# Splitting the activation quantise, transpose and down-projection hand-off into halves for the last two FFN token tiles

A Trainium2 kernel in raw Bass, reviewed for correctness before it was run.

## The reference

~~~python
import numpy as np
import jax
import jax.numpy as jnp
def _softmax(x, axis=-1):
    return jax.nn.softmax(x, axis=axis)
def _gelu(x):
    return jax.nn.gelu(x, approximate=True)
def _silu(x):
    return jax.nn.silu(x)
def _sigmoid(x):
    return jax.nn.sigmoid(x)
def _layernorm(x, axis=-1, eps=1e-05):
    m = jnp.mean(x, axis=axis, keepdims=True)
    v = jnp.var(x, axis=axis, keepdims=True)
    return (x - m) / jnp.sqrt(v + eps)
def _scatter_add(tgt, idx, src, axis=0):
    return tgt.at[idx].add(src)
def _segment_sum(src, seg, n):
    return jax.ops.segment_sum(src, seg, n)
kernel_name = 'mk_xattn_ffn_d1_seqx_r4_d64875'
def setup_inputs(seed: int=0):
    np.random.seed(seed)
    _w = jnp.asarray
    def _rec_inputs():
        import jax
        import jax.numpy as jnp
        _rk = jax.random.key(seed)
        x = -0.000125 + 0.9999 * jax.random.normal(jax.random.fold_in(_rk, 1), (8, 256, 512), jnp.float32)
        _lenS = 256 - jax.random.randint(jax.random.fold_in(_rk, 7), (8,), 0, max(1, 256 // 4) + 1, jnp.int32)
        _lenS2 = 256 - jax.random.randint(jax.random.fold_in(_rk, 8), (8,), 0, max(1, 256 // 4) + 1, jnp.int32)
        _ctx_2048P = jax.random.normal(jax.random.fold_in(_rk, 11), (8, 16, 512), jnp.float32)
        _ctx_2048c = jax.random.dirichlet(jax.random.fold_in(_rk, 511), 0.3 * jnp.ones((16,), jnp.float32), (8, 256))
        _ctx_2048t = jnp.einsum('bsk,bkd->bsd', _ctx_2048c, _ctx_2048P)
        _ctx_2048t = _ctx_2048t * jax.lax.rsqrt(jnp.mean(jnp.square(_ctx_2048t)) + 1e-12) * 0.953939
        ctx_2048 = -1.52775e-05 + 0.999936 * (_ctx_2048t + 0.3 * jax.random.normal(jax.random.fold_in(_rk, 611), (8, 256, 512), jnp.float32))
        _validS = jnp.arange(256)[None, :] < _lenS[:, None]
        _validS2 = jnp.arange(256)[None, :] < _lenS2[:, None]
        _causal = jnp.tril(jnp.ones((256, 256), dtype=bool))
        mask_BxS2_ff1 = jnp.where(jnp.ones((8, 256), dtype=bool), 1.0, 0.0).astype(jnp.float32)
        return (x, ctx_2048, mask_BxS2_ff1)
    x, ctx_2048, mask_BxS2_ff1 = _rec_inputs()
    def _L0_xattn_setup():
        import jax, jax.numpy as jnp
        import numpy as np
        H = 512
        NH = 16
        HD = H // NH
        FD = 64
        key = jax.random.key(seed)
        ks = jax.random.split(key, 12)
        B, S = (4, 1024)
        s = 1.0 / np.sqrt(H)
        sf = 1.0 / np.sqrt(HD)
        return {'query': jax.random.normal(ks[0], (B, S, H), jnp.float32), 'key': jax.random.normal(ks[1], (B, S, H), jnp.float32), 'value': jax.random.normal(ks[2], (B, S, H), jnp.float32), 'attention_mask': jnp.ones((B, S), jnp.float32), 'Wq': jax.random.normal(ks[3], (H, H), jnp.float32) * s, 'bq': jnp.zeros((H,), jnp.float32), 'Wk': jax.random.normal(ks[4], (H, H), jnp.float32) * s, 'bk': jnp.zeros((H,), jnp.float32), 'Wv': jax.random.normal(ks[5], (H, H), jnp.float32) * s, 'bv': jnp.zeros((H,), jnp.float32), 'Wqf': jax.random.normal(ks[6], (FD, HD), jnp.float32) * sf, 'Wkf': jax.random.normal(ks[7], (FD, HD), jnp.float32) * sf, 'Wo': jax.random.normal(ks[8], (H, H), jnp.float32) * s, 'bo': jnp.zeros((H,), jnp.float32)}
    _L0_xattn_all = _L0_xattn_setup()
    _L0_xattn_in = {k: v for k, v in _L0_xattn_all.items() if k in ('Wq', 'bq', 'Wk', 'bk', 'Wv', 'bv', 'Wqf', 'Wkf', 'Wo', 'bo')}
    del _L0_xattn_all
    def _L0_ffn_setup():
        import jax, jax.numpy as jnp
        import numpy as np
        EPS = 1e-05
        LN_EPS = 1e-06
        def activation_quant(x):
            scale = 127.0 / jnp.clip(jnp.max(jnp.abs(x), axis=-1, keepdims=True), EPS, None)
            return jnp.clip(jnp.round(x * scale), -128.0, 127.0) / scale
        def weight_quant(w):
            scale = 1.0 / jnp.clip(jnp.mean(jnp.abs(w)), EPS, None)
            return jnp.clip(jnp.round(w * scale), -1.0, 1.0) / scale
        def bit_linear(x, w):
            xq = x + jax.lax.stop_gradient(activation_quant(x) - x)
            wq = w + jax.lax.stop_gradient(weight_quant(w) - w)
            return jnp.einsum('bsh,oh->bso', xq, wq)
        def subln(x, g):
            var = jnp.mean(jnp.square(x), axis=-1, keepdims=True)
            return x * jax.lax.rsqrt(var + LN_EPS) * g
        key = jax.random.key(seed)
        k1, k2, k3, k4 = jax.random.split(key, 4)
        H, I = (512, 2048)
        B, S = (4, 512)
        return {'x': jax.random.normal(k1, (B, S, H), dtype=jnp.float32), 'w_gate': jax.random.normal(k2, (I, H), dtype=jnp.float32) * 0.02, 'w_up': jax.random.normal(k3, (I, H), dtype=jnp.float32) * 0.02, 'w_down': jax.random.normal(k4, (H, I), dtype=jnp.float32) * 0.02, 'subln_weight': jnp.ones((I,), dtype=jnp.float32)}
    _L0_ffn_all = _L0_ffn_setup()
    _L0_ffn_in = {k: v for k, v in _L0_ffn_all.items() if k in ('w_gate', 'w_up', 'w_down', 'subln_weight')}
    del _L0_ffn_all
    return {'x': x, 'ctx_2048': ctx_2048, 'mask_BxS2_ff1': mask_BxS2_ff1, 'L0_xattn_Wq': _L0_xattn_in['Wq'], 'L0_xattn_bq': _L0_xattn_in['bq'], 'L0_xattn_Wk': _L0_xattn_in['Wk'], 'L0_xattn_bk': _L0_xattn_in['bk'], 'L0_xattn_Wv': _L0_xattn_in['Wv'], 'L0_xattn_bv': _L0_xattn_in['bv'], 'L0_xattn_Wqf': _L0_xattn_in['Wqf'], 'L0_xattn_Wkf': _L0_xattn_in['Wkf'], 'L0_xattn_Wo': _L0_xattn_in['Wo'], 'L0_xattn_bo': _L0_xattn_in['bo'], 'L0_ffn_w_gate': _L0_ffn_in['w_gate'], 'L0_ffn_w_up': _L0_ffn_in['w_up'], 'L0_ffn_w_down': _L0_ffn_in['w_down'], 'L0_ffn_subln_weight': _L0_ffn_in['subln_weight']}
def reference(x, ctx_2048, mask_BxS2_ff1, L0_xattn_Wq, L0_xattn_bq, L0_xattn_Wk, L0_xattn_bk, L0_xattn_Wv, L0_xattn_bv, L0_xattn_Wqf, L0_xattn_Wkf, L0_xattn_Wo, L0_xattn_bo, L0_ffn_w_gate, L0_ffn_w_up, L0_ffn_w_down, L0_ffn_subln_weight):
    import jax
    import jax.numpy as jnp
    def _L0_xattn_ref(query, key, value, attention_mask, Wq, bq, Wk, bk, Wv, bv, Wqf, Wkf, Wo, bo):
        import jax, jax.numpy as jnp
        import numpy as np
        H = 512
        NH = 16
        HD = H // NH
        FD = 64
        B, Sq, _ = query.shape
        Sk = key.shape[1]
        def heads(x, W, b, S):
            return (x @ W.T + b).reshape(B, S, NH, HD).transpose(0, 2, 1, 3)
        q = heads(query, Wq, bq, Sq)
        k = heads(key, Wk, bk, Sk)
        v = heads(value, Wv, bv, Sk)
        q_prime = jax.nn.relu(jnp.einsum('bhnd,fd->bhnf', q, Wqf))
        k_prime = jax.nn.relu(jnp.einsum('bhnd,fd->bhnf', k, Wkf))
        k_prime = k_prime * attention_mask[:, None, :, None]
        kv = jnp.einsum('bhnf,bhne->bhfe', k_prime, v)
        qkv = jnp.einsum('bhmf,bhfe->bhme', q_prime, kv)
        k_sum = jnp.sum(k_prime, axis=2)
        qk_sum = jnp.einsum('bhmf,bhf->bhm', q_prime, k_sum)[..., None]
        out = qkv / (qk_sum + 1e-08)
        out = out.transpose(0, 2, 1, 3).reshape(B, Sq, H)
        return out @ Wo.T + bo
    def _L0_ffn_ref(x, w_gate, w_up, w_down, subln_weight):
        import jax, jax.numpy as jnp
        import numpy as np
        EPS = 1e-05
        LN_EPS = 1e-06
        def activation_quant(x):
            scale = 127.0 / jnp.clip(jnp.max(jnp.abs(x), axis=-1, keepdims=True), EPS, None)
            return jnp.clip(jnp.round(x * scale), -128.0, 127.0) / scale
        def weight_quant(w):
            scale = 1.0 / jnp.clip(jnp.mean(jnp.abs(w)), EPS, None)
            return jnp.clip(jnp.round(w * scale), -1.0, 1.0) / scale
        def bit_linear(x, w):
            xq = x + jax.lax.stop_gradient(activation_quant(x) - x)
            wq = w + jax.lax.stop_gradient(weight_quant(w) - w)
            return jnp.einsum('bsh,oh->bso', xq, wq)
        def subln(x, g):
            var = jnp.mean(jnp.square(x), axis=-1, keepdims=True)
            return x * jax.lax.rsqrt(var + LN_EPS) * g
        gate = bit_linear(x, w_gate)
        up = bit_linear(x, w_up)
        activated = up * jnp.square(jax.nn.relu(gate))
        activated = subln(activated, subln_weight)
        return bit_linear(activated, w_down)
    x = x + _L0_xattn_ref(_layernorm(x, axis=-1), ctx_2048, ctx_2048, mask_BxS2_ff1, L0_xattn_Wq, L0_xattn_bq, L0_xattn_Wk, L0_xattn_bk, L0_xattn_Wv, L0_xattn_bv, L0_xattn_Wqf, L0_xattn_Wkf, L0_xattn_Wo, L0_xattn_bo)
    x = x + _L0_ffn_ref(_layernorm(x, axis=-1), L0_ffn_w_gate, L0_ffn_w_up, L0_ffn_w_down, L0_ffn_subln_weight)
    return x
_drawn_inputs = setup_inputs
def setup_inputs(seed=0):
    import zlib
    import numpy as np
    out = dict(_drawn_inputs(seed))
    spreads = {'L0_xattn_bq': (0.0, 0.502),
     'L0_xattn_bk': (0.0, 0.502),
     'L0_xattn_bv': (0.0, 0.1),
     'L0_xattn_bo': (0.0, 0.1),
     'L0_ffn_subln_weight': (1.0, 0.2)}
    factors = {}
    for name, (base, spread) in spreads.items():
        noise = np.random.default_rng([zlib.crc32(name.encode()), seed]).standard_normal(out[name].shape)
        drawn = base * np.exp(spread * noise) if base else spread * noise
        out[name] = jnp.asarray(drawn.astype(out[name].dtype))
    for name, factor in factors.items():
        out[name] = (out[name] * factor).astype(out[name].dtype)
    return out
~~~

## The kernel before

This version passed the check below.

Parts that the change does not touch are left out, as marked.

~~~python
from contextlib import ExitStack
import concourse.bass as bass
from concourse import mybir
F32 = mybir.dt.float32
F16 = mybir.dt.float16
BF16 = mybir.dt.bfloat16
I16 = mybir.dt.int16
I16 = mybir.dt.int16
I8 = mybir.dt.int8
ALU = mybir.AluOpType
ACT = mybir.ActivationFunctionType
AX_X = mybir.AxisListType.X
RADD = bass.bass_isa.ReduceOp.add
P = 128
B, S, H = 8, 256, 512
NH, HD, FD, FF = 16, 32, 64, 2048
T = B * S
NT = T // P
GT = 4
G = NT // GT
GN = GT * P
BPG = GN // S
TPB = S // P
KC = H // P
PAIRS = NH // 2
FK = FF // P
NC = 3 * KC
ROUND = 1.5 * 2.0 ** 23
CW = FF // 2
NCH = NC * FF // CW
CPM = NCH // 3
KVW = 2 * HD + 2
XT = 3
STATS2_AT = range(3, 9)
LARGEST2_AT, SCALE2_AT, QUANTISE2_AT, CUBES2_AT = 9, 10, (10, 11), 11
NB = FF // 512
PAIRED = 3
EARLY = 12
LAG = 3
QUAD = P // HD
W_SCALE = 16.0
F_SCALE = 4.0
KV_DOWN = 2.0 ** -8
DEN_SCALE = W_SCALE * F_SCALE * 4.0
LN_EPS, SUB_EPS, CLIP_EPS, DEN_EPS = 1e-5, 1e-6, 1e-5, 1e-8
def units(text):
    return [(u[0], int(u[1:])) for u in text.split()]
TURNS = [
    units(
        "F0 F1 F2 F3 F4 F5 F6 F7 Q0 Q1 S0 S1 S2 S3 "
        "R0 R1 R2 R3 Q2 Q3 K0 V0 R4 R5 R6 R7 K1 K2 "
        "N0 N1 K3 N2 N3 N4 N5 V1 V2 W0 N6 N7 V3 "),
    units(
        "F0 F1 F2 F3 O0 F4 F5 O1 F6 F7 S0 S1 Q0 Q1 "
        "Q2 O2 R0 R1 R2 R3 K0 V0 Q3 S2 S3 K1 R4 R5 "
        "R6 R7 O3 K2 V1 N0 N1 N2 N3 N4 N5 V2 K3 V3 "
        "N6 N7 W0 "),
    units(
# ... lines 59 to 68 left out
LAST_BANKS = {"R0": 0, "R1": 1, "R2": 2, "R3": 3, "R4": 4, "R5": 5, "R6": 6, "R7": 7,
              "N0": 4, "N1": 5, "N2": 6, "N3": 7, "N4": 4, "N5": 5, "N6": 6, "N7": 7,
              "O2": 6, "O3": 7, "P0": 6, "P1": 7, "P2": 6, "P3": 7}
ACT_AFTER = [
# ... lines 73 to 140 left out
DVE_AFTER = [
# ... lines 142 to 181 left out
STAGES = {
# ... lines 183 to 193 left out
PER = {s: sum(1 for u in TURNS[1] if u[0] == s) for s in STAGES}
OWN = [s for s in STAGES if s != "G"]
# ... lines 196 to 221 left out
BANK, BEFORE = lay_out()
# ... lines 223 to 237 left out
def layer_kernel(nc, x, ctxT, maskT, wqT, wkT, wvT, woT, wqfT, wkfT, bqT, bkT, bv, bo, wffn, sublnw, out):
    with ExitStack() as top:
        def keep(name, shape, dt=F32):
            return top.enter_context(nc.sbuf_tensor(name, shape, dt))
        ps = top.enter_context(nc.psum_tensor("ps", [P, 8, 512], F32))
# ... lines 243 to 251 left out
        xqb_ok = top.enter_context(nc.semaphore("xqb_ok"))
        xqT_in = [top.enter_context(nc.semaphore(f"xqT_in_{k}")) for k in range(XT)]
        ln2 = SecondLN(keep, lambda name: top.enter_context(nc.semaphore(name)), xs, xq, xmax)
        layer(nc, ps, xs, tern, area, ln2, wmean, x, ctxT, maskT, wqT, wkT, wvT, woT, wqfT, wkfT,
              bqT, bkT, bv, bo, wffn, xq, xqb, xqT, xqb_ok, xqT_in, xmax, sublnw, out)
def layer(nc, ps, xs, tern, area, ln2, wmean, x, ctxT, maskT, wqT, wkT, wvT, woT, wqfT, wkfT,
          bqT, bkT, bv, bo, wffn, xq, xqb, xqT, xqb_ok, xqT_in, xmax, sublnw, out):
    with ExitStack() as ctx:
        def sb(name, shape, dt=F32):
            return ctx.enter_context(nc.sbuf_tensor(name, shape, dt))
        def sem(name):
            return ctx.enter_context(nc.semaphore(name))
# ... lines 264 to 313 left out
        RAW = NC * FF // 2 // CW
# ... lines 315 to 360 left out
        def normed(n):
            return o32[:, n - 1, :] if n in (1, 2) else xn[:, :]
        def landed(n):
            return 16 * (n // 2 + 1)
        def raw_place(m, j):
            if m == 0:
                return j, 1
            if m == 1:
                return (CPM + j // 2, 1) if j % 2 else (CPM // 2 + j // 2, 2)
            return CPM + j % 4, 2 if j >= CPM // 2 else 3
        SUM_ORDER = ((0, 1, 2, 3, 4, 5, 6, 7), (1, 3, 5, 7, 0, 2, 4, 6), (4, 5, 6, 7, 0, 1, 2, 3))
        def chunk_source(c):
            m, j = divmod(c, CPM)
            if m == 2 and j >= CPM // 2:
                return again[j - CPM // 2]
            return raw[:, raw_place(m, j)[0]]
        R2 = 4
        HALF = FF // 2
        w32 = w16[:, :, :, :].rearrange("p k c n -> p (k c n)").bitcast(F32)
        subln = w32[:, 0:FF]
        relu = w32[:, 2 * FF:2 * FF + 1024].rearrange("p (k n) -> p k n", k=2)
        square = w32[:, 2 * FF + 1024:3 * FF].bitcast(BF16)
        relu2 = qkT[:, :, :, :].rearrange("p k c n -> p (k c n)").bitcast(F32).rearrange("p (k n) -> p k n", k=R2)
        acts = (w32[:, FF:2 * FF], fh[:, :].bitcast(F32))
        actg = (v16[:, :, :, :, :].rearrange("p k t a n -> p (k t a n)").bitcast(F32)[:, 0:FF], fl[:, :].bitcast(F32))
        aq = [b.rearrange("p k n -> p (k n)").bitcast(BF16) for b in (xn2[:, :, :], o2[:, :, :])]
        aqT = [b.bitcast(BF16).rearrange("p c (k n) -> p (c k) n", n=P) for b in (
            ctxh[:, :, :], ctxl[:, :, :], xT[:, 0:KC, :])]
        res = o32
        cube = sb("cube", [P, NT])
        cube2 = sb("cube2", [P, NT])
        down_scale = sb("down_scale", [P, 1])
        k3 = sb("k3", [P, 1])
        ssq, fsd, top = sb("ssq", [P, NT]), sb("sdf", [P, NT]), sb("top", [P, NT])
        qs, dq = sb("qs", [P, NT]), sb("dq", [P, NT])
        amax = sb("amax", [P, NT, 2])
        mx, inv = sb("mx", [P, 1]), sb("inv", [P, 1])
        var, nt, frstd = sb("var", [P, 2]), sb("nt", [P, 2]), sb("rstdf", [P, 2])
        eps = sb("eps", [P, 1])
        subln_in = sem("subln_in")
        G_filled, U_filled, relu_ok, relu2_ok = sem("G_filled"), sem("U_filled"), sem("relu_ok"), sem("relu2_ok")
        acts_ok, actg_ok, ssq_ok = sem("acts_ok"), sem("actg_ok"), sem("ssq_ok")
        cube_ok, sd_ok, qs_ok = sem("cube_ok"), sem("sd_ok"), sem("qs_ok")
        scaled_ok, aq_ok = sem("scaled_ok"), sem("aq_ok")
        D_filled, res_ok = sem("D_filled"), sem("res_ok")
        aqT_in = [sem(f"aqT_in_{k}") for k in range(LAG)]
        last_aqT_in = [sem(f"last_aqT_in_{h}") for h in range(2)]
        out_done = [sem(f"out_done_{k}") for k in range(2)]
        ffn_chain = sem("ffn_chain")
        gate_w = [tern[:, c, :] for c in range(KC)]
        up_w = [tern[:, KC + c, :] for c in range(KC)]
        down_w = tern[:, 2 * KC:3 * KC, :].rearrange("p c (k n) -> p (c k) n", n=H)
        out_dram = out.rearrange("(t p) h -> t p h", p=P)
        def gate_bank(u):
            return ps[:, 2 * (u % PAIRED), :]
        def up_bank(u):
            return ps[:, 2 * (u % PAIRED) + 1, :]
        def down_bank(s):
            return ps[:, 6 + s % 2, :]
        def landed_in(s, ring):
            return 16 * (s // ring + 1)
        block = ctx.enter_context(nc.Block())
        @block.sync
        def _(sp):
            for c in range(KC):
# ... lines 426 to 544 left out
            raw_down_again(0)
            sp.dma_start(subln, sublnw.rearrange("(a n) -> a n", a=1).broadcast_to((P, FF))).then_inc(subln_in, 16)
            raw_down_again(1)
            raw_down_again(2)
            raw_down_again(3)
            turn_o(3, 0)
            turn_o(3, 1)
            turn_o(3, 2)
            turn_o(3, 3)
            def store(t):
                sp.wait_ge(res_ok, t + 1)
                sp.dma_start(out_dram[t], res[:, t % 2, :]).then_inc(out_done[t % 2], 16)
            for s in range(NT + LAG + 1):
                if s > LAG and s != NT:
                    store(s - LAG - 1)
                j = s + 2
                if j < NT:
                    sp.wait_ge(xqb_ok, j + 1)
                    if j >= XT:
                        sp.wait_ge(U_filled, NB * (j - XT + 1))
                    sp.dma_start_transpose(xqT[:, j % XT], xqb[:, j % 2, :]).then_inc(xqT_in[j % XT], 16)
                if s == NT:
                    sp.wait_ge(D_filled, s - LAG)
                    for h in range(2):
                        sp.wait_ge(aq_ok, s + h)
                        sp.dma_start_transpose(aqT[(s - 1) % LAG][:, FK // 2 * h:FK // 2 * h + FK // 2],
                                               aq[(s - 1) % 2][:, HALF * h:HALF * h + HALF])\
                            .then_inc(last_aqT_in[h], 16)
                    store(s - LAG - 1)
                elif 1 <= s < NT:
                    sp.wait_ge(aq_ok, s)
                    if s > LAG:
                        sp.wait_ge(D_filled, s - LAG)
                    sp.dma_start_transpose(aqT[(s - 1) % LAG], aq[(s - 1) % 2])\
                        .then_inc(aqT_in[(s - 1) % LAG], 16)
            for k in range(2):
                sp.wait_ge(out_done[k], 16 * NT // 2)
        @block.gpsimd
        def _(pool):
            nc.gpsimd.memset(featf, 0.0).then_inc(feat_zero, 1)
            nc.gpsimd.memset(magic[:, 0:1], ROUND).then_inc(magic_ok, 1)
            nc.gpsimd.memset(magic[:, 1:2], -ROUND).then_inc(magic_ok, 1)
            nc.gpsimd.memset(zero[:, :], 0.0).then_inc(magic_ok, 1)
            nc.gpsimd.memset(ones[:, :], 1.0).then_inc(magic_ok, 1)
            nc.gpsimd.memset(eps[:, :], SUB_EPS).then_inc(magic_ok, 1)
            nc.gpsimd.memset(kvf[:, :, :, :], 0.0).then_inc(kv_zero, 1)
            def mask_columns(o):
                if o == G:
                    return
                if o > 0:
                    pool.wait_ge(filled["S"], o * 2 * BPG)
                for m, v in ((maskh, vh), (maskl, vl)):
                    nc.gpsimd.tensor_copy(v[:, :, :, 2 * HD], m[:, o * GT:o * GT + GT].unsqueeze(2)
                                          .broadcast_to((P, GT, PAIRS))).then_inc(mask_cols, 1)
            def context_high(o):
                if o == G:
                    return
                pool.wait_ge(ctx_in[o], 16)
                pool.wait_ge(filled["K"], o * KC)
                pool.wait_ge(filled["V"], o * GT)
                pool.wait_ge(magic_ok, 3)
                nc.gpsimd.tensor_tensor(ctxh[:, 0, :], ctxf[:, 0, :], zero[:, :].broadcast_to((P, GN)), ALU.add)\
                    .then_inc(ctx_high, 1)
                for c in range(1, KC):
                    nc.gpsimd.tensor_scalar(ctxh[:, c, :], ctxf[:, c, :], 1.0, 0.0, ALU.mult, ALU.add)\
                        .then_inc(ctx_high, 1)
            def context_low(o):
                if o == G:
                    return
                for c in range(KC):
                    pool.wait_ge(ctx_high, o * KC + c + 1)
                    nc.gpsimd.tensor_tensor(ctxl[:, c, :], ctxf[:, c, :], ctxh[:, c, :], ALU.subtract)\
                        .then_inc(ctx_split, 1)
            def add_bias(o, t):
                pool.wait_ge(bo_in, 16)
                pool.wait_ge(xn_ok, o * GT + t + 1)
                xt = xs[:, o * GT + t, :]
                nc.gpsimd.tensor_tensor(xt, xt, bob[:, :], ALU.add).then_inc(xb_ok, 1)
            def x_tile(o, t):
                n = o * GT + t
                pool.wait_ge(xn_ok, n + 1)
                if n > 3:
                    pool.wait_ge(xT_in[n % 2], landed(n - 2))
                pool.wait_ge(magic_ok, 3)
                x, both = normed(n), split_x(n)
                nc.gpsimd.tensor_tensor(both[:, 0:H], x, zero[:, :].broadcast_to((P, H)), ALU.add).then_inc(xn_high, 1)
                pool.wait_ge(xn_high, n + 1)
                nc.gpsimd.tensor_tensor(both[:, H:2 * H], x, both[:, 0:H], ALU.subtract).then_inc(xn_split, 1)
            def o_tile(o, t):
                n = o * GT + t
                pool.wait_ge(drained["N"], 2 * n + 2)
                if n > 1:
                    pool.wait_ge(oT_in[n % 2], landed(n - 2))
                else:
                    pool.wait_ge(xT_in[n % 2], landed(GT - 2 + n))
                nc.gpsimd.tensor_tensor(o2[:, n % 2, 0:H], o32[:, n % 2, :], zero[:, :].broadcast_to((P, H)), ALU.add)\
                    .then_inc(o_high, 1)
                pool.wait_ge(o_high, n + 1)
                nc.gpsimd.tensor_tensor(o2[:, n % 2, H:2 * H], o32[:, n % 2, :], o2[:, n % 2, 0:H], ALU.subtract)\
                    .then_inc(o_split, 1)
            def kv_low(o):
                pool.wait_ge(kv_high, o + 1)
                nc.gpsimd.tensor_tensor(kvl[:, :], kvf[:, :], kvh[:, :], ALU.subtract).then_inc(kv_split, 1)
            for t in range(GT):
                x_tile(0, t)
            pool.wait_ge(bias_ok, 4)
            mask_columns(0)
            context_high(1)
# ... lines 653 to 684 left out
            context_low(3)
            pool.wait_ge(quantised, 1)
            for j in range(2):
                pool.wait_ge(ctx_split, G * KC)
                nc.gpsimd.tensor_copy(xqb[:, j, :], xq[:, j, :]).then_inc(xqb_ok, 1)
            x_tile(3, 0)
            kv_low(2)
            add_bias(2, 0)
            x_tile(3, 1)
            x_tile(3, 2)
            o_tile(2, 0)
            add_bias(2, 1)
            o_tile(2, 1)
            x_tile(3, 3)
            o_tile(2, 2)
            add_bias(2, 2)
            o_tile(2, 3)
            add_bias(2, 3)
            mask_columns(3)
            def whole(s):
                pool.wait_ge(scaled_ok, s + 1)
                if s > 1:
                    pool.wait_ge(aqT_in[(s - 2) % LAG], landed_in(s - 2, LAG))
                low = actg[s % 2].bitcast(I16).rearrange("p (n k) -> p n k", k=2)[:, :, 0]
                nc.gpsimd.tensor_copy(aq[s % 2], low).then_inc(aq_ok, 1)
            def subln_quarter(s, c):
                if c == 0 and s + 2 < NT:
                    j = s + 2
                    pool.wait_ge(xqT_in[s % XT], landed_in(s, XT))
                    pool.wait_ge(quantised, j // 2 + 1)
                    nc.gpsimd.tensor_copy(xqb[:, j % 2, :], xq[:, j, :]).then_inc(xqb_ok, 1)
                if s == 0 and c == 0:
                    pool.wait_ge(subln_in, 16)
                    pool.wait_ge(filled["S"], G * 2 * BPG)
                if c == 0 and s > 1:
                    pool.wait_ge(aq_ok, s - 1)
                q = slice(512 * c, 512 * c + 512)
                pool.wait_ge(acts_ok, NB * s + c + 1)
                nc.gpsimd.tensor_tensor(actg[s % 2][:, q], acts[s % 2][:, q], subln[:, q], ALU.mult)\
                    .then_inc(actg_ok, 1)
                if c == (3 if s < NT - 1 else 2) and s > 0:
                    whole(s - 1)
            add_bias(3, 0)
            kv_low(3)
            subln_quarter(0, 0)
            subln_quarter(0, 1)
            o_tile(3, 0)
            o_tile(3, 1)
            o_tile(3, 2)
            o_tile(3, 3)
            subln_quarter(0, 2)
            add_bias(3, 1)
            subln_quarter(0, 3)
            add_bias(3, 2)
            add_bias(3, 3)
            for s in range(1, NT):
                for c in range(NB):
                    subln_quarter(s, c)
        @block.scalar
        def _(act):
# ... lines 745 to 764 left out
            def normalise(o, t):
                n = o * GT + t
                act.wait_ge(rstd_ok, o + 1)
                if n > 2:
                    act.wait_ge(xn_split, n if n > GT - 1 else 1)
                nc.scalar.activation(normed(n), xs[:, n, :], ACT.Identity, bias=shift[:, t:t + 1],
                                     scale=rstd[:, t:t + 1]).then_inc(xn_ok, 1)
# ... lines 772 to 810 left out
            def extra(o, what, at):
                if what == "kvh":
# ... lines 813 to 815 left out
                    nc.scalar.activation(kvh[:, :], kvf[:, :], ACT.Copy).then_inc(kv_high, 1)
                if what == "wo" and o == 0:
                    weight("o")
                if what == "weigh" and o < 3:
                    weigh(o, at)
                if what == "root1" and o + 1 < G:
                    root(lnv, ln_var, sd, ln_sd, o + 2)
                if what == "norm" and o + 1 < G:
                    normalise(o + 1, at)
                if what == "root2" and o > 0:
                    root(ln2.var, ln2.var_ok, ln2.sd, ln2.sd_ok, o)
                if what == "chunk" and o > 0:
                    chunk((o - 1) * CPM + at)
            def quarter(s, c):
# ... lines 830 to 834 left out
                act.wait_ge(relu_ok, u + 1)
                if u >= R2:
                    act.wait_ge(acts_ok, u - R2 + 1)
                nc.scalar.activation(relu2[:, u % R2, :], relu[:, u % 2, :], ACT.Square).then_inc(relu2_ok, 1)
            def squares(s):
                act.wait_ge(acts_ok, NB * s + NB)
                if s > 0:
                    act.wait_ge(ssq_ok, s)
                nc.scalar.activation(square, acts[s % 2], ACT.Square, accum_out=ssq[:, s:s + 1])\
                    .then_inc(ssq_ok, 1)
            def root_of_sum(s):
                act.wait_ge(magic_ok, 5)
                act.wait_ge(cube_ok, max(1, s // GT))
                act.wait_ge(ssq_ok, s + 1)
                nc.scalar.activation(fsd[:, s:s + 1], ssq[:, s:s + 1], ACT.Sqrt, bias=eps[:, :],
                                     scale=cube2[:, s:s + 1]).then_inc(sd_ok, 1)
            def scaled(s):
                act.wait_ge(qs_ok, s + 1)
                width = FF if s < NT - 1 else HALF
                for at in range(0, FF, width):
                    part = actg[s % 2][:, at:at + width]
                    nc.scalar.activation(part, part, ACT.Identity, bias=magic[:, 0:1], scale=qs[:, s:s + 1])\
                        .then_inc(scaled_ok, 1)
            def step(s, c):
                quarter(s, c)
                if c == 0 and s > 0:
                    squares(s - 1)
                    root_of_sum(s - 1)
                if c == 2 and s > 0:
                    scaled(s - 1)
                if c == 3 and s == LARGEST2_AT:
                    root(ln2.var, ln2.var_ok, ln2.sd, ln2.sd_ok, G)
            for o in range(G):
                for at, (stage, g, i) in zip(TURNS[o], turn(o)):
                    if stage in "FQRKV":
                        acc = ps[:, BANK[stage, g, i], :]
                        if stage == "F":
                            if o > 0:
                                act.wait_ge(filled["N"], o * 2 * GT)
                            t, h = divmod(i, 2)
                            hi("F", g * 2 * GT + i + 1,
                               kf[0][:, t].rearrange("p (j h n) -> p j h n", j=2, h=2)[:, :, h],
                               acc.rearrange("p (j n) -> p j n", j=2), ACT.Relu)
                        elif stage == "Q":
                            act.wait_ge(filled["F"], (g + 1) * 2 * GT)
                            hi("Q", g * KC + i + 1, qkTh[:, i, :], acc, ACT.Identity, bias=bqk[:, 1, i:i + 1])
                        elif stage == "R":
                            act.wait_ge(filled["S"], g * 2 * BPG + (2 if i < QUAD else 4))
                            hi("R", g * PAIRS + i + 1, qf[0][:, i, :], acc, ACT.Relu)
                        elif stage == "K":
                            act.wait_ge(filled["R"], o * PAIRS + (i // 2 + 1) * QUAD)
                            hi_k(g, i)
                        elif stage == "V":
                            act.wait_ge(filled["S"], o * 2 * BPG + (2 if i < TPB else 4))
                            hi_v(g, i)
                    elif stage == "G":
                        step(*divmod(i, NB))
                    for what, *n in ACT_AFTER[o].get(at, ()):
                        extra(o, what, n[0] if n else None)
            for u in range(EARLY, NB * NT):
                step(*divmod(u, NB))
# ... lines 896 to 899 left out
        def _(dve):
# ... lines 901 to 907 left out
            def weight(n, count):
                dve.wait_ge(w_high, count)
                nc.vector.scalar_tensor_tensor(out=wl[n][:, :, :], in0=wf[n], scalar=W_SCALE,
                                               in1=wh[n][:, :, :], op0=ALU.mult, op1=ALU.subtract)\
                    .then_inc(w_low, 1)
            def low(stage, count, out, in0, in1, scalar, op0):
                dve.wait_ge(high[stage], count)
                nc.vector.scalar_tensor_tensor(out=out, in0=in0, scalar=scalar, in1=in1, op0=op0,
# ... lines 916 to 1003 left out
            def extra(o, what, n):
# ... lines 1005 to 1011 left out
                if o > 0:
# ... lines 1013 to 1016 left out
                    if what == "cubes2":
                        dve.drain()
                        cubes(slice(NT - 2 * GT, NT - GT))
                    if what == "large2":
                        ln2.largest(nc, dve, link)
# ... lines 1022 to 1025 left out
            def cubes(c):
# ... lines 1027 to 1029 left out
                flink(nc.vector.tensor_tensor(cube2[:, c], cube[:, c], cube[:, c], ALU.mult))
                i = nc.vector.tensor_scalar(cube2[:, c], cube2[:, c], 1.0 / FF, None, ALU.mult)
                i.then_inc(cube_ok, 1)
            def multiply(s, c):
# ... lines 1034 to 1038 left out
            def largest(s, h):
                dve.wait_ge(actg_ok, NB * s + 2 * h + 2)
                return nc.vector.tensor_reduce(amax[:, s, h:h + 1],
                                               actg[s % 2][:, HALF * h:HALF * h + HALF], AX_X,
                                               ALU.max, apply_absolute_value=True)
            def quantiser(s):
                col = slice(s, s + 1)
                flink(largest(s, 1))
                flink(nc.vector.scalar_tensor_tensor(out=mx[:, :], in0=amax[:, s, 0:1], scalar=amax[:, s, 1:2],
                                                    in1=cube[:, col], op0=ALU.max, op1=ALU.mult))
                dve.wait_ge(sd_ok, s + 1)
                flink(nc.vector.scalar_tensor_tensor(out=top[:, col], in0=fsd[:, col], scalar=CLIP_EPS,
                                                    in1=mx[:, :], op0=ALU.mult, op1=ALU.max))
                flink(nc.vector.reciprocal(inv[:, :], top[:, col]))
                nc.vector.tensor_scalar(qs[:, col], inv[:, :], 127.0, cube[:, col], ALU.mult, ALU.mult)\
                    .then_inc(qs_ok, 1)
            def result_scales(pair):
                flink(nc.vector.tensor_tensor(var[:, :], ssq[:, pair], cube2[:, pair], ALU.mult))
                flink(nc.vector.tensor_scalar(var[:, :], var[:, :], SUB_EPS, None, ALU.add))
                newton(nc, flink, fsd[:, pair], var, nt, frstd)
                flink(nc.vector.scalar_tensor_tensor(out=dq[:, pair], in0=frstd[:, :], scalar=down_scale[:, 0:1],
                                                    in1=top[:, pair], op0=ALU.mult, op1=ALU.mult))
            def whole_last():
                s = NT - 1
                dve.wait_ge(aqT_in[(s - 2) % LAG], landed_in(s - 2, LAG))
                for h in range(2):
                    dve.wait_ge(scaled_ok, s + h + 1)
                    part = slice(HALF * h, HALF * h + HALF)
                    nc.vector.tensor_scalar(aq[s % 2][:, part], actg[s % 2][:, part], ROUND, None, ALU.subtract)\
                        .then_inc(aq_ok, 1)
            def result(s):
                dve.wait_ge(D_filled, s + 1)
                if s > 1:
                    dve.wait_ge(out_done[s % 2], landed_in(s - 2, 2))
                nc.vector.scalar_tensor_tensor(out=res[:, s % 2, :], in0=down_bank(s), scalar=dq[:, s:s + 1],
                                               in1=xs[:, s, :], op0=ALU.mult, op1=ALU.add).then_inc(res_ok, 1)
            def last_group(s):
                if s in STATS2_AT:
                    for n in (2 * STATS2_AT.index(s), 2 * STATS2_AT.index(s) + 1):
                        ln2.statistic(nc, G - 1, *divmod(n, 3))
                if s == LARGEST2_AT:
                    ln2.largest(nc, dve, flink)
                if s == SCALE2_AT:
                    ln2.scale(nc, dve, flink, 0, G - 1)
                if s in QUANTISE2_AT:
                    half = 2 * QUANTISE2_AT.index(s)
                    ln2.quantise(nc, 0, G - 1, (half, half + 1)).then_inc(quantised, 1)
                if s == CUBES2_AT:
                    cubes(slice(NT - GT, NT))
            def first_scales():
                flink(nc.vector.tensor_tensor(k3[:, :], wmean[:, 0:1], wmean[:, 0:1], ALU.mult))
                flink(nc.vector.tensor_scalar(k3[:, :], k3[:, :], wmean[:, 1:2], 127.0 ** -3, ALU.mult, ALU.mult))
                nc.vector.tensor_scalar(down_scale[:, :], wmean[:, 2:3], 1.0 / 127.0, None, ALU.mult)
                cubes(slice(0, NT - 2 * GT))
            def step(s, c):
                if s < NT:
                    multiply(s, c)
                if c == 0:
                    if 1 <= s <= NT:
                        quantiser(s - 1)
                    if s == NT:
                        whole_last()
                    if s > LAG:
                        result(s - LAG - 1)
                    last_group(s)
                if c == 2:
                    if s in range(2, NT + 1, 2):
                        result_scales(slice(s - 2, s))
                if c == 3 and s < NT:
                    largest(s, 0)
            for o in range(G):
# ... lines 1110 to 1140 left out
        def _(pe):
# ... lines 1142 to 1151 left out
            def bank_free(stage, o, i):
                for before, group, index in BEFORE[stage, o, i]:
                    pe.wait_ge(winv_ok if before == "W" else drained[before], group * PER[before] + index + 1)
            def key_features(o, t):
                for h in range(2):
                    bank_free("F", o, 2 * t + h)
                pe.wait_ge(feat_ok, 1)
                pe.wait_ge(drained["K"], o * KC + KC)
                terms = ((qkTh, feath), (qkTl, feath), (qkTh, featl))
                for c in range(KC):
                    for n, (k, f) in enumerate(terms):
                        for h in range(2):
                            rows = slice(64 * h, 64 * h + 64)
                            acc = ps[:, BANK["F", o, 2 * t + h], :].rearrange("p (j r k f) -> p j k r f", j=2, r=2, k=2)
                            mm = nc.tensor.matmul(acc[:, c // 2, c % 2], k[rows, c, t * P:(t + 1) * P],
                                                  f[rows, 0, P * h:P * h + P], start=(n == 0),
                                                  stop=(n == len(terms) - 1))
                            if n == len(terms) - 1 and c == KC - 1:
                                mm.then_inc(filled["F"], 1)
            def query_features(o, j):
                for r in range(QUAD):
                    bank_free("R", o, QUAD * j + r)
                pe.wait_ge(drained["Q"], o * KC + 2 * j + 2)
                terms = ((feath, qkTh), (feath, qkTl), (featl, qkTh))
                for n, (f, q) in enumerate(terms):
                    for k in range(2):
                        for r in range(QUAD):
                            rows = slice(HD * r, HD * r + HD)
                            mm = nc.tensor.matmul(ps[FD * k:FD * k + FD, BANK["R", o, QUAD * j + r], :],
                                                  f[rows, 1, FD * r:FD * r + FD], q[rows, 2 * j + k, :],
                                                  start=(n == 0), stop=(n == len(terms) - 1))
                            if n == len(terms) - 1 and k == 1:
                                mm.then_inc(filled["R"], 1)
            def gate_up(s, c):
                u = NB * s + c
                pe.wait_ge(xqT_in[s % XT], landed_in(s, XT))
                pe.wait_ge(signed, 2 * CPM)
                if u < PAIRED:
                    bank_free("G", 0, u)
                for weights, acc, free, fill in ((gate_w, gate_bank(u), relu_ok, G_filled),
                                                 (up_w, up_bank(u), acts_ok, U_filled)):
                    if u >= PAIRED:
                        pe.wait_ge(free, u - PAIRED + 1)
                    for k in range(KC):
                        mm = nc.tensor.matmul(acc, xqT[:, s % XT, k, :], weights[k][:, 512 * c:512 * c + 512],
                                              start=(k == 0), stop=(k == KC - 1))
                    mm.then_inc(fill, 1)
            def down(s):
                if s < NT - 1:
                    pe.wait_ge(aqT_in[s % LAG], landed_in(s, LAG))
                if s >= 2:
                    pe.wait_ge(res_ok, s - 1)
                else:
                    pe.wait_ge(signed, NCH)
                    pe.wait_ge(drained["O"], G * GT - 1 + s)
                for k in range(FK):
                    if s == NT - 1 and k % (FK // 2) == 0:
                        pe.wait_ge(last_aqT_in[k // (FK // 2)], 16)
                    mm = nc.tensor.matmul(down_bank(s), aqT[s % LAG][:, k, :], down_w[:, k, :],
                                          start=(k == 0), stop=(k == FK - 1))
                mm.then_inc(D_filled, 1)
            def unit(stage, o, i):
                if stage == "F":
                    if i % 2 == 0:
                        key_features(o, i // 2)
                    return
                if stage == "R":
                    if i % QUAD == 0:
                        query_features(o, i // QUAD)
                    return
                if stage == "G":
                    gate_up(*divmod(i, NB))
                    return
                bank_free(stage, o, i)
                ps_bank = ps[:, BANK[stage, o, i], :]
                if stage == "K":
                    pe.wait_ge(ctx_split, (o + 1) * KC)
                    mm = products(ps_bank, [x for c in range(KC) for x in channels_first("k", (ctxh, ctxl), c, i)])
                elif stage == "Q":
                    pe.wait_ge(w_low, 1)
                    for k in range(2):
                        pe.wait_ge(xT_in[k], landed(o * GT + 2 + k))
                    mm = products(ps_bank, [x for c in range(KC) for x in channels_first("q", xTs, c, i)])
                elif stage == "V":
                    pe.wait_ge(ctx_split, (o + 1) * KC)
                    mm = products(ps_bank, [x for c in range(KC) for x in tokens_first("v", (ctxh, ctxl), c, i)])
                elif stage == "O":
                    pe.wait_ge(w_low, 2)
                    pe.wait_ge(oT_in[i % 2], landed(o * GT + i))
                    mm = products(ps_bank, [x for c in range(KC) for x in tokens_first("o", oTs, c, i)])
                elif stage == "W":
                    pe.wait_ge(weighed, (o + 1) * CPM)
                    pe.wait_ge(magic_ok, 4)
                    mm = nc.tensor.matmul(ps_bank[:, 0:CPM], ones[:, :], wsum[:, o * CPM:(o + 1) * CPM],
                                          start=True, stop=True)
                elif stage == "S":
                    b, j = divmod(i, 2)
                    pe.wait_ge(drained["F"], o * 2 * GT + 2 * TPB * (b + 1))
                    pe.wait_ge(drained["V"], o * GT + TPB * (b + 1))
                    pe.wait_ge(mask_cols, o * 2 + 2)
                    for k in range(4):
                        a = 4 * j + k
# ... lines 1254 to 1257 left out
                elif stage == "N":
                    t, j = divmod(i, 2)
                    pe.wait_ge(kv_split, o + 1)
                    pe.wait_ge(drained["R"], o * PAIRS + 4 * j + 4)
                    for k in range(4):
                        a = 4 * j + k
# ... lines 1264 to 1266 left out
            for c in range(KC):
                pe.wait_ge(wk_low, c + 1)
                pe.wait_ge(ctx_split, c + 1)
                for m in range(KC):
                    mm = products(ps[:, BANK["K", 0, m], :], channels_first("k", (ctxh, ctxl), c, m),
                                  c == 0, c == KC - 1)
                    if c == KC - 1:
                        mm.then_inc(filled["K"], 1)
            pe.wait_ge(wv_low, KC)
            for t in range(GT):
                products(ps[:, BANK["V", 0, t], :], [x for c in range(KC) for x in
# ... lines 1278 to 1342 left out
def kernel(**inputs):
# ... lines 1344 to 1366 left out
    aps = {k: nc.dram_tensor(f"in_{k}", v.shape, F32, kind="ExternalInput").ap() for k, v in arrays.items()}
    out = nc.dram_tensor("out", (T, H), F32, kind="ExternalOutput").ap()
# ... lines 1369 to 1372 left out
~~~

## The change

The feed-forward tail already handled the last token tile in two column halves, so that its transpose and down projection could start before the whole row was quantised. This version extends that to the last two tiles through a constant `HALVED = NT - 2`. ScalarE scales each of these tiles in two 1024-column pieces, GpSimd (tile 14) or VectorE (tile 15) converts each piece, the sync queue transposes each half on its own semaphore, and the down matmuls wait half by half. The scaling and conversion of tile 14 also move behind the last quarter of tile 15, so that the critical chain of the last tile is served first.

~~~diff
--- before.py
+++ after.py
@@ -36,8 +36,9 @@
 NB = FF // 512
 PAIRED = 3
 EARLY = 12
 LAG = 3
+HALVED = NT - 2
 QUAD = P // HD
 W_SCALE = 16.0
 F_SCALE = 4.0
 KV_DOWN = 2.0 ** -8
@@ -403,9 +404,9 @@
         cube_ok, sd_ok, qs_ok = sem("cube_ok"), sem("sd_ok"), sem("qs_ok")
         scaled_ok, aq_ok = sem("scaled_ok"), sem("aq_ok")
         D_filled, res_ok = sem("D_filled"), sem("res_ok")
         aqT_in = [sem(f"aqT_in_{k}") for k in range(LAG)]
-        last_aqT_in = [sem(f"last_aqT_in_{h}") for h in range(2)]
+        last_aqT_in = [[sem(f"last_aqT_in_{s}_{h}") for h in range(2)] for s in range(2)]
         out_done = [sem(f"out_done_{k}") for k in range(2)]
         ffn_chain = sem("ffn_chain")
         gate_w = [tern[:, c, :] for c in range(KC)]
         up_w = [tern[:, KC + c, :] for c in range(KC)]
@@ -562,17 +563,19 @@
                     sp.wait_ge(xqb_ok, j + 1)
                     if j >= XT:
                         sp.wait_ge(U_filled, NB * (j - XT + 1))
                     sp.dma_start_transpose(xqT[:, j % XT], xqb[:, j % 2, :]).then_inc(xqT_in[j % XT], 16)
-                if s == NT:
-                    sp.wait_ge(D_filled, s - LAG)
+                if s > HALVED and s <= NT:
+                    t = s - 1
+                    sp.wait_ge(D_filled, t - LAG + 1)
                     for h in range(2):
-                        sp.wait_ge(aq_ok, s + h)
-                        sp.dma_start_transpose(aqT[(s - 1) % LAG][:, FK // 2 * h:FK // 2 * h + FK // 2],
-                                               aq[(s - 1) % 2][:, HALF * h:HALF * h + HALF])\
-                            .then_inc(last_aqT_in[h], 16)
-                    store(s - LAG - 1)
-                elif 1 <= s < NT:
+                        sp.wait_ge(aq_ok, HALVED + 2 * (t - HALVED) + h + 1)
+                        sp.dma_start_transpose(aqT[t % LAG][:, FK // 2 * h:FK // 2 * h + FK // 2],
+                                               aq[t % 2][:, HALF * h:HALF * h + HALF])\
+                            .then_inc(last_aqT_in[t - HALVED][h], 16)
+                    if s == NT:
+                        store(s - LAG - 1)
+                elif 1 <= s <= HALVED:
                     sp.wait_ge(aq_ok, s)
                     if s > LAG:
                         sp.wait_ge(D_filled, s - LAG)
                     sp.dma_start_transpose(aqT[(s - 1) % LAG], aq[(s - 1) % 2])\
@@ -701,13 +704,16 @@
             o_tile(2, 3)
             add_bias(2, 3)
             mask_columns(3)
             def whole(s):
-                pool.wait_ge(scaled_ok, s + 1)
                 if s > 1:
                     pool.wait_ge(aqT_in[(s - 2) % LAG], landed_in(s - 2, LAG))
                 low = actg[s % 2].bitcast(I16).rearrange("p (n k) -> p n k", k=2)[:, :, 0]
-                nc.gpsimd.tensor_copy(aq[s % 2], low).then_inc(aq_ok, 1)
+                width = FF if s < HALVED else HALF
+                for h in range(FF // width):
+                    pool.wait_ge(scaled_ok, s + h + 1)
+                    part = slice(width * h, width * h + width)
+                    nc.gpsimd.tensor_copy(aq[s % 2][:, part], low[:, part]).then_inc(aq_ok, 1)
             def subln_quarter(s, c):
                 if c == 0 and s + 2 < NT:
                     j = s + 2
                     pool.wait_ge(xqT_in[s % XT], landed_in(s, XT))
@@ -721,9 +727,9 @@
                 q = slice(512 * c, 512 * c + 512)
                 pool.wait_ge(acts_ok, NB * s + c + 1)
                 nc.gpsimd.tensor_tensor(actg[s % 2][:, q], acts[s % 2][:, q], subln[:, q], ALU.mult)\
                     .then_inc(actg_ok, 1)
-                if c == (3 if s < NT - 1 else 2) and s > 0:
+                if c == 3 and s > 0:
                     whole(s - 1)
             add_bias(3, 0)
             kv_low(3)
             subln_quarter(0, 0)
@@ -849,9 +855,9 @@
                 nc.scalar.activation(fsd[:, s:s + 1], ssq[:, s:s + 1], ACT.Sqrt, bias=eps[:, :],
                                      scale=cube2[:, s:s + 1]).then_inc(sd_ok, 1)
             def scaled(s):
                 act.wait_ge(qs_ok, s + 1)
-                width = FF if s < NT - 1 else HALF
+                width = FF if s < HALVED else HALF
                 for at in range(0, FF, width):
                     part = actg[s % 2][:, at:at + width]
                     nc.scalar.activation(part, part, ACT.Identity, bias=magic[:, 0:1], scale=qs[:, s:s + 1])\
                         .then_inc(scaled_ok, 1)
@@ -859,9 +865,9 @@
                 quarter(s, c)
                 if c == 0 and s > 0:
                     squares(s - 1)
                     root_of_sum(s - 1)
-                if c == 2 and s > 0:
+                if c == (2 if s <= HALVED else 3) and s > 0:
                     scaled(s - 1)
                 if c == 3 and s == LARGEST2_AT:
                     root(ln2.var, ln2.var_ok, ln2.sd, ln2.sd_ok, G)
             for o in range(G):
@@ -1061,9 +1067,9 @@
             def whole_last():
                 s = NT - 1
                 dve.wait_ge(aqT_in[(s - 2) % LAG], landed_in(s - 2, LAG))
                 for h in range(2):
-                    dve.wait_ge(scaled_ok, s + h + 1)
+                    dve.wait_ge(scaled_ok, s + h + 2)
                     part = slice(HALF * h, HALF * h + HALF)
                     nc.vector.tensor_scalar(aq[s % 2][:, part], actg[s % 2][:, part], ROUND, None, ALU.subtract)\
                         .then_inc(aq_ok, 1)
             def result(s):
@@ -1196,18 +1202,18 @@
                         mm = nc.tensor.matmul(acc, xqT[:, s % XT, k, :], weights[k][:, 512 * c:512 * c + 512],
                                               start=(k == 0), stop=(k == KC - 1))
                     mm.then_inc(fill, 1)
             def down(s):
-                if s < NT - 1:
+                if s < HALVED:
                     pe.wait_ge(aqT_in[s % LAG], landed_in(s, LAG))
                 if s >= 2:
                     pe.wait_ge(res_ok, s - 1)
                 else:
                     pe.wait_ge(signed, NCH)
                     pe.wait_ge(drained["O"], G * GT - 1 + s)
                 for k in range(FK):
-                    if s == NT - 1 and k % (FK // 2) == 0:
-                        pe.wait_ge(last_aqT_in[k // (FK // 2)], 16)
+                    if s >= HALVED and k % (FK // 2) == 0:
+                        pe.wait_ge(last_aqT_in[s - HALVED][k // (FK // 2)], 16)
                     mm = nc.tensor.matmul(down_bank(s), aqT[s % LAG][:, k, :], down_w[:, k, :],
                                           start=(k == 0), stop=(k == FK - 1))
                 mm.then_inc(D_filled, 1)
             def unit(stage, o, i):
~~~

## The check

The check is the build for the chip, then a run in the instruction-level simulator with its race detector on. The run must end, and the outputs must be finite and agree with the reference within bounds. The ways it can end:

A. it passes
B. a data race: two accesses to the same memory (SBUF, PSUM or DRAM) that nothing orders, a PSUM bank conflict among them
C. a semaphore race: a wait that different increments can meet, or an increment or clear that is not ordered with a wait and can change what the wait sees
D. deadlock or hang: instructions wait on each other for ever, whether the build finds the cycle, the simulator stops, or the run times out
E. NaN or inf turns up in an output or on the way
F. wrong values: finite, but they differ from the reference by more than the check allows
G. a read of memory that was never written or still holds another tile's data, or an access out of bounds
H. the build refuses the kernel: no space, an operand or instruction that the hardware rules do not allow, or a check of the builder such as low-precision accumulation
I. the chip stops the program with an error

## The review, before the run

Constants: NT=16, NB=4, LAG=3, FK=16, HALF=1024, HALVED=14.

**`aq_ok`, the only touched semaphore with two producers.** Pool increments it in `whole(0..13)` (1 to 14) and twice in `whole(14)` (meant as 15 and 16). DVE increments it twice in `whole_last` (meant as 17 and 18). SP waits for `HALVED + 2 * (t - HALVED) + h + 1`, which is 15 and 16 for tile 14 and 17 and 18 for tile 15. The totals agree, but these numbers identify a tile only if both Pool increments precede both DVE increments.

In the old code that order came from `if c == (3 if s < NT - 1 else 2) and s > 0`. `whole(14)` was issued before `subln_quarter(15, 3)`. The increment of that quarter makes `actg_ok` 64, which `largest(15, 1)` awaits. The chain then ran through `qs_ok` 16 and `scaled(15)` to `scaled_ok` and `whole_last`.

The new line is `if c == 3 and s > 0`, so `whole(14)` follows the `actg_ok` increment that releases DVE. After `actg_ok` reaches 64 two paths run freely:
- Pool: wait for `scaled_ok` 15, copy half 0, wait for 16, copy half 1, with an `aq_ok` increment after each copy.
- DVE and ACT: `quantiser(15)`, `scaled(15)`, `scaled_ok` 17 and 18, then `whole_last` with its two `aq_ok` increments.

The other waits of `whole_last` do not join the paths. `aqT_in[1]` at 80 means tile 13's transpose landed, which needs only `aq_ok` 14. `scaled_ok` 17 proves that ACT scaled tile 14, not that Pool copied it. The shown waits of `result(11)` and `scaled(15)` do not depend on `whole(14)` either.

SP's waits for 15 and 16 can therefore be met by DVE's increments for tile 15. SP would then transpose `aq[0]` before Pool has written it. Likely timing puts Pool first, since DVE still needs a reduction, a scalar chain and an ACT pass, so values would probably be right in one run. No wait guarantees that order, and a race detector should object to the semaphore itself.

**`scaled_ok`.** ACT alone increments it: 14 for tiles 0 to 13, then 15 and 16, then 17 and 18. `whole(14)` waits for 15 and 16, and `whole_last` waits for `s + h + 2`, which is 17 and 18. Safe.

**`aqT` reuse.** Tile 14 uses slot 2 after `D_filled` 12 (tile 11 consumed). Tile 15 uses slot 0 after 13 (tile 12 consumed). Both follow from `t - LAG + 1`. Safe.

**`aqT_in` and `last_aqT_in`.** Tile 14 no longer increments `aqT_in[2]`. The last shown waits on the ring are for tiles 12 and 13, each 80 on its own semaphore. `down(14)` and `down(15)` use four one-shot semaphores at 16. Safe.

**`aq` reuse.** `whole(14)` writes `aq[0]` after tile 12's transpose, and `whole_last` writes `aq[1]` after tile 13's. Pool's second half and SP's read of the first half are disjoint columns. Safe.

**`actg` reuse.** `subln_quarter(15, 0)` waits for `aq_ok` 14, so tile 13 has been read. DVE's increments come causally after that wait. Safe.

**Deadlock.** `scaled(14)` after `quarter(15, 3)` needs `qs_ok` 15 from DVE's `step(15, 0)`, which does not need it back. `subln_quarter(15, 3)` does not depend on `whole(14)`. No cycle seen. Stores 12 to 15 still occur at s=16 to 19.

**Shapes and numerics.** `low[:, part]` keeps the stride-2 int16 view and the 1024-column destination matches. The transpose halves use chunks 0 to 7 and 8 to 15. The arithmetic is unchanged. Two more semaphores are a slight allocation risk.

**Least trust:** `whole(s - 1)` placed after the last `actg_ok` increment while `aq_ok` is shared by Pool and DVE.

A 10%, B 8%, C 76%, D 2%, E 0%, F 2%, G 1%, H 1%, I 0%.

Forecast: C.

## The result

The version failed with a semaphore race.

~~~text
SemaphoreRace: DVE (I-3488) increments semaphore 222:aq_ok from 16 to 17 and is not ordered after SP (I-375)'s wait for it >= 15, which can be met by Pool (I-923) (incremented it to 15) and also by this update: on hardware the wait may pass after either.
~~~

## The repair

A later version passed the same check. Against the failing version:

~~~diff
--- before.py
+++ after.py
@@ -399,18 +399,19 @@
         var, nt, frstd = sb("var", [P, 2]), sb("nt", [P, 2]), sb("rstdf", [P, 2])
         eps = sb("eps", [P, 1])
         subln_in = sem("subln_in")
         G_filled, U_filled, relu_ok, relu2_ok = sem("G_filled"), sem("U_filled"), sem("relu_ok"), sem("relu2_ok")
         acts_ok, actg_ok, ssq_ok = sem("acts_ok"), sem("actg_ok"), sem("ssq_ok")
         cube_ok, sd_ok, qs_ok = sem("cube_ok"), sem("sd_ok"), sem("qs_ok")
         scaled_ok, aq_ok = sem("scaled_ok"), sem("aq_ok")
         D_filled, res_ok = sem("D_filled"), sem("res_ok")
         aqT_in = [sem(f"aqT_in_{k}") for k in range(LAG)]
+        last_aq_ok = sem("last_aq_ok")
         last_aqT_in = [[sem(f"last_aqT_in_{s}_{h}") for h in range(2)] for s in range(2)]
         out_done = [sem(f"out_done_{k}") for k in range(2)]
         ffn_chain = sem("ffn_chain")
         gate_w = [tern[:, c, :] for c in range(KC)]
         up_w = [tern[:, KC + c, :] for c in range(KC)]
         down_w = tern[:, 2 * KC:3 * KC, :].rearrange("p c (k n) -> p (c k) n", n=H)
         out_dram = out.rearrange("(t p) h -> t p h", p=P)
         def gate_bank(u):
             return ps[:, 2 * (u % PAIRED), :]
@@ -562,19 +563,19 @@
                 if j < NT:
                     sp.wait_ge(xqb_ok, j + 1)
                     if j >= XT:
                         sp.wait_ge(U_filled, NB * (j - XT + 1))
                     sp.dma_start_transpose(xqT[:, j % XT], xqb[:, j % 2, :]).then_inc(xqT_in[j % XT], 16)
                 if s > HALVED and s <= NT:
                     t = s - 1
                     sp.wait_ge(D_filled, t - LAG + 1)
                     for h in range(2):
-                        sp.wait_ge(aq_ok, HALVED + 2 * (t - HALVED) + h + 1)
+                        sp.wait_ge(last_aq_ok if t == NT - 1 else aq_ok, (0 if t == NT - 1 else HALVED) + h + 1)
                         sp.dma_start_transpose(aqT[t % LAG][:, FK // 2 * h:FK // 2 * h + FK // 2],
                                                aq[t % 2][:, HALF * h:HALF * h + HALF])\
                             .then_inc(last_aqT_in[t - HALVED][h], 16)
                     if s == NT:
                         store(s - LAG - 1)
                 elif 1 <= s <= HALVED:
                     sp.wait_ge(aq_ok, s)
                     if s > LAG:
                         sp.wait_ge(D_filled, s - LAG)
@@ -1065,19 +1066,19 @@
                 flink(nc.vector.scalar_tensor_tensor(out=dq[:, pair], in0=frstd[:, :], scalar=down_scale[:, 0:1],
                                                     in1=top[:, pair], op0=ALU.mult, op1=ALU.mult))
             def whole_last():
                 s = NT - 1
                 dve.wait_ge(aqT_in[(s - 2) % LAG], landed_in(s - 2, LAG))
                 for h in range(2):
                     dve.wait_ge(scaled_ok, s + h + 2)
                     part = slice(HALF * h, HALF * h + HALF)
                     nc.vector.tensor_scalar(aq[s % 2][:, part], actg[s % 2][:, part], ROUND, None, ALU.subtract)\
-                        .then_inc(aq_ok, 1)
+                        .then_inc(last_aq_ok, 1)
             def result(s):
                 dve.wait_ge(D_filled, s + 1)
                 if s > 1:
                     dve.wait_ge(out_done[s % 2], landed_in(s - 2, 2))
                 nc.vector.scalar_tensor_tensor(out=res[:, s % 2, :], in0=down_bank(s), scalar=dq[:, s:s + 1],
                                                in1=xs[:, s, :], op0=ALU.mult, op1=ALU.add).then_inc(res_ok, 1)
             def last_group(s):
                 if s in STATS2_AT:
                     for n in (2 * STATS2_AT.index(s), 2 * STATS2_AT.index(s) + 1):
~~~

## Which parts matter

Each of these was run through the same check:

- only the part of the repair at lines 408 to 408 (from `last_aqT_in = [[sem(f"last_aqT_in_{s}_{h}") for h in range(2)] for s i`) of the failing version: failed with a semaphore race, as before
- the repair without its part at lines 571 to 571 (from `sp.wait_ge(aq_ok, HALVED + 2 * (t - HALVED) + h + 1)`) of the failing version: deadlocked ("DeadlockException: Deadlock detected! / simulate(): machine quiescent with 38 timeline(s) still parked — deadlock: /   core 0 I-3515: parked on SemWait { wait: SyncWait { sync_type: semaphore, id: 233, ant_name: Some("out_done_0"), wait_mode: sem_ge_imm, wait_value: Some(112), wait_reg: None }, receive_overhead_ns: 7 }")
- the repair without its part at lines 1074 to 1074 (from `.then_inc(aq_ok, 1)`) of the failing version: failed with a semaphore race, as before

## Why

**The fault.** `aq_ok` has two producers, and the change removed the order between them.

Pool adds 1 in each of `whole(0)` to `whole(13)`, which makes 14. It adds 2 more in `whole(14)`, meant as 15 and 16. DVE adds 2 in `whole_last`, meant as 17 and 18. SP waits with `sp.wait_ge(aq_ok, HALVED + 2 * (t - HALVED) + h + 1)`, which is 15 and 16 for tile 14, then 17 and 18 for tile 15. A count can stand for a tile here only if both Pool increments precede both DVE increments.

In the version before, `if c == (3 if s < NT - 1 else 2) and s > 0` placed `whole(14)` ahead of `subln_quarter(15, 3)`. That quarter brings `actg_ok` to 64, and `largest(15, 1)` waits for 64. DVE's increments therefore came after Pool's through `qs_ok`, `scaled(15)` and `scaled_ok`.

The new `if c == 3 and s > 0` places `whole(14)` after that release. From `actg_ok` 64 on, no shown wait orders Pool's two copies against DVE's increments in `whole_last`. Of tile 14, the wait `dve.wait_ge(scaled_ok, s + h + 2)` shows only that ACT scaled it, not that Pool copied it. The wait on `aqT_in[1]` concerns tile 13.

**The message.** By count, the wait for 15 is tile 14's first half, Pool's increment to 15 is the first copy of `whole(14)`, and DVE's step from 16 to 17 is the first half of `whole_last`. In the simulated run Pool came first. Nothing orders it so: DVE's update could have been the one that took 14 to 15.

The waits for 17 and 18 cannot be misled. Any three of the four last increments include DVE's first, and 18 needs all four. The hazard is to tile 14.

**The repair.** Three lines act together:
- `last_aq_ok = sem("last_aq_ok")` declares the semaphore. Alone it leaves the race as before.
- `.then_inc(last_aq_ok, 1)` in `whole_last` takes DVE off `aq_ok`. Without it the race stays.
- The changed SP wait takes tile 15 to `last_aq_ok` at 1 and 2. Without it the run deadlocks.

The deadlock follows from the counts. On SP, at s = 16, the wait for `aq_ok` 17 comes before tile 15's transposes, and `store(12)` follows them. `aq_ok` stops at 16, so SP parks. On DVE, `result(14)` follows `whole_last` and waits for `out_done[0]` at 16·7 = 112. `store(12)` is the seventh even store and the one that would supply it. The parked wait named by the tool has that semaphore and value, and `result(14)` is the only shown wait for it.

This is a cure. Each of the two semaphores now has one producer that increments in program order, so 15 and 16 mean Pool's halves of tile 14 and nothing else. The freedom between Pool and DVE remains, but no wait confuses them.

The repair leaves the `scaled_ok` counts, the nested `last_aqT_in` semaphores, the `D_filled` waits and the half-width slices as they were.

**Not settled.** No run removes the declaration alone, where the other two lines would lack their name. Moving `whole(14)` back ahead of the last quarter might also restore the order (not run). The runs do not show whether DVE would ever win the race, or whether the failing version's values were right.

## On a chip

It could do harm: if DVE's increments arrived before Pool's, SP could transpose `aq[0]` while it still held tile 12's values in whole or in part, and tile 14's output could then be wrong with no error. This rests on the code and on the Trainium skill's page "Trainium Architecture — The Big Picture", which says the engines run in parallel and synchronise only through semaphores. No chip run is shown, and Pool came first in the simulated run, so how often it would strike is unknown.

## The review in hindsight

The review was right, and for the reason the tool gave. The deciding step was to ask what the counts assume: "these numbers identify a tile only if both Pool increments precede both DVE increments." It did not stop at matching totals, which do agree at 18.

It then found the edge that had supplied the order, the old position of `whole(14)` before the `actg_ok` increment to 64, and saw that `if c == 3 and s > 0` removed it. It also tested the remaining waits of `whole_last` as substitutes: "`scaled_ok` 17 proves that ACT scaled tile 14, not that Pool copied it."

It separated likely timing from guaranteed order, noting that Pool would probably be first. That matches the message, in which DVE's update went from 16 to 17. The low chance given to wrong values and the high one to a semaphore race follow from that distinction.

No real flaw shows in the parts that bear on the fault.

## What to carry to other kernels

When two engines increment one semaphore and a wait uses a count below the full total, look for the chain that orders one engine's increments against the other's; matching totals do not show which engine met that wait. When a change moves a producer past an increment that releases another engine, look again at every semaphore those two engines share, since the old position may have been the only order. Here a separate semaphore for DVE's increments removed the dependence on that order, but its increment and its wait had to move together: leaving out the increment's move kept the race, and leaving out the wait's move gave a deadlock.
